# A change to a kernel

A Trainium2 kernel in raw Bass. Each change is traced through the code before it is run; then its result is given, and at the end why.

## The reference

~~~python
import numpy as np
import jax
import jax.numpy as jnp
def _softmax(x, axis=-1):
    return jax.nn.softmax(x, axis=axis)
def _gelu(x):
    return jax.nn.gelu(x, approximate=True)
def _silu(x):
    return jax.nn.silu(x)
def _sigmoid(x):
    return jax.nn.sigmoid(x)
def _layernorm(x, axis=-1, eps=1e-05):
    m = jnp.mean(x, axis=axis, keepdims=True)
    v = jnp.var(x, axis=axis, keepdims=True)
    return (x - m) / jnp.sqrt(v + eps)
def _scatter_add(tgt, idx, src, axis=0):
    return tgt.at[idx].add(src)
def _segment_sum(src, seg, n):
    return jax.ops.segment_sum(src, seg, n)
kernel_name = 'mk_adj_resnorm_d2_adj_r2_045291'
def setup_inputs(seed: int=0):
    np.random.seed(seed)
    _w = jnp.asarray
    def _rec_inputs():
        import jax
        import jax.numpy as jnp
        _gk = jax.random.key(seed)
        x = -8.776e-05 + 1 * jax.random.normal(jax.random.fold_in(_gk, 1), (10000, 128), jnp.float32)
        _a = jax.random.bernoulli(jax.random.fold_in(_gk, 2), 0.0002, (10000, 10000))
        _a = jnp.logical_or(_a, jnp.eye(10000, dtype=bool))
        _af = _a.astype(jnp.float32)
        _af = _af * jax.random.uniform(jax.random.fold_in(_gk, 3), (10000, 10000), jnp.float32, 0.05, 1)
        adj = _af
        return (x, adj)
    x, adj = _rec_inputs()
    def _L0_gnn_setup():
        import jax, jax.numpy as jnp
        import numpy as np
        N_USER = 10000
        N_ITEM = 10000
        HID = 128
        key = jax.random.key(seed)
        k1, k2, k3, k4, k5, k6, k7 = jax.random.split(key, 7)
        scale = 1.0 / np.sqrt(HID)
        return {'user_feat': jax.random.normal(k1, (N_USER, HID), dtype=jnp.float32), 'item_feat': jax.random.normal(k2, (N_ITEM, HID), dtype=jnp.float32), 'adj': jax.random.uniform(k3, (N_USER, N_ITEM), dtype=jnp.float32), 'W_item': jax.random.uniform(k4, (HID, HID), dtype=jnp.float32, minval=-scale, maxval=scale), 'b_item': jax.random.uniform(k5, (HID,), dtype=jnp.float32, minval=-scale, maxval=scale), 'W_user': jax.random.uniform(k6, (HID, HID), dtype=jnp.float32, minval=-scale, maxval=scale), 'b_user': jax.random.uniform(k7, (HID,), dtype=jnp.float32, minval=-scale, maxval=scale)}
    _L0_gnn_all = _L0_gnn_setup()
    _L0_gnn_in = {k: v for k, v in _L0_gnn_all.items() if k in ('item_feat', 'W_item', 'b_item', 'W_user', 'b_user')}
    del _L0_gnn_all
    def _L1_gnn_setup():
        import jax, jax.numpy as jnp
        import numpy as np
        N = 4096
        F_IN = 128
        F_OUT = 128
        key = jax.random.key(seed)
        k1, k2, k3 = jax.random.split(key, 3)
        H = jax.random.normal(k1, (N, F_IN), dtype=jnp.float32)
        A_tilde = jax.random.uniform(k2, (N, N), dtype=jnp.float32)
        limit = np.sqrt(6.0 / (F_IN + F_OUT)).astype(np.float32)
        W = jax.random.uniform(k3, (F_IN, F_OUT), dtype=jnp.float32, minval=-limit, maxval=limit)
        return {'H': H, 'A_tilde': A_tilde, 'W': W}
    _L1_gnn_all = _L1_gnn_setup()
    _L1_gnn_in = {k: v for k, v in _L1_gnn_all.items() if k in ('W',)}
    del _L1_gnn_all
    return {'x': x, 'adj': adj, 'L0_gnn_item_feat': _L0_gnn_in['item_feat'], 'L0_gnn_W_item': _L0_gnn_in['W_item'], 'L0_gnn_b_item': _L0_gnn_in['b_item'], 'L0_gnn_W_user': _L0_gnn_in['W_user'], 'L0_gnn_b_user': _L0_gnn_in['b_user'], 'L1_gnn_W': _L1_gnn_in['W']}
def reference(x, adj, L0_gnn_item_feat, L0_gnn_W_item, L0_gnn_b_item, L0_gnn_W_user, L0_gnn_b_user, L1_gnn_W):
    import jax
    import jax.numpy as jnp
    def _L0_gnn_ref(user_feat, item_feat, adj, W_item, b_item, W_user, b_user):
        import jax, jax.numpy as jnp
        import numpy as np
        N_USER = 10000
        N_ITEM = 10000
        HID = 128
        h = item_feat @ W_item.T + b_item
        b = user_feat @ W_user.T + b_user
        return jax.nn.relu(adj @ h + b)
    def _L1_gnn_ref(H, A_tilde, W):
        import jax, jax.numpy as jnp
        import numpy as np
        N = 4096
        F_IN = 128
        F_OUT = 128
        d_inv_sqrt = jnp.sum(A_tilde, axis=1) ** (-0.5)
        A_norm = d_inv_sqrt[:, None] * A_tilde * d_inv_sqrt[None, :]
        H_next = A_norm @ H @ W
        return jax.nn.relu(H_next)
    x = _layernorm(x + _L0_gnn_ref(x, L0_gnn_item_feat, adj, L0_gnn_W_item, L0_gnn_b_item, L0_gnn_W_user, L0_gnn_b_user), axis=-1)
    x = _layernorm(x + _L1_gnn_ref(x, adj, L1_gnn_W), axis=-1)
    return x
_drawn_inputs = setup_inputs
def setup_inputs(seed=0):
    import zlib
    import numpy as np
    out = dict(_drawn_inputs(seed))
    spreads = {}
    factors = {}
    for name, (base, spread) in spreads.items():
        noise = np.random.default_rng([zlib.crc32(name.encode()), seed]).standard_normal(out[name].shape)
        drawn = base * np.exp(spread * noise) if base else spread * noise
        out[name] = jnp.asarray(drawn.astype(out[name].dtype))
    for name, factor in factors.items():
        out[name] = (out[name] * factor).astype(out[name].dtype)
    return out
~~~

## The kernel

This version passes the check below. Parts that the changes do not touch are left out, as marked.

~~~python
from contextlib import ExitStack
import concourse.bass as bass
from concourse import mybir
P = 128
F32 = mybir.dt.float32
BF16 = mybir.dt.bfloat16
U32 = mybir.dt.uint32
I32 = mybir.dt.int32
ALU = mybir.AluOpType
ACT = mybir.ActivationFunctionType
AX_X = mybir.AxisListType.X
EPS = 1e-5
GROUP = 4
NB = 20
PIECES = 4
SLOTS = 16
CH = 3
RING = 4
# ... lines 19 to 22 left out
def gnn_kernel(nc, x, adj, item, W_item, b_item, W_user, b_user, W1, out):
    N, D = x.shape
    assert D == P
    NT = -(-N // P)
    TAIL0 = N - P
    NFULL = N // P
    REST = N - NFULL * P
    PAIRS = (NT - 1) // 2
    assert NT == 2 * PAIRS + 1 and 0 < REST
    C = D + 1
    CW = N // NB
    HALF = CW // 2
    BPP = NB // PIECES
    PW = N // PIECES
    NE = CH * P
    OWN = (CH - 1) * P
    GROUPS = -(-NT // GROUP)
    RING2 = 2 * GROUP
    NF = 2 + SLOTS
    assert CW * NB == N and NB % PIECES == 0 and NB <= 24 and CW <= 512
    x1_dram = nc.dram_tensor("x1_scratch", (N, D), F32, kind="Internal").ap()
    y_dram = nc.dram_tensor("y_scratch", (N, D), F32, kind="Internal").ap()
    adj_flat = adj.rearrange("a (b o) -> (a b) o", o=1)
    with ExitStack() as ctx:
# ... lines 47 to 50 left out
        def sem(name):
            return ctx.enter_context(nc.semaphore(name))
        adj_rows = [sb(f"adj_rows{b}", [P, N]) for b in range(2)]
        feat = sb("feat", [P, NT, C])
        xall = feat[:, :, 0:D]
        signs = [sb(f"signs{p}", [P, PW], BF16) for p in range(PIECES)]
        sgn = [sb(f"sgn{b}", [P, PIECES]) for b in range(2)]
        pow2 = sb("pow2", [P, NB, P], BF16)
        ident = sb("ident", [P, P])
        before = sb("before", [P, P])
# ... lines 61 to 78 left out
        sgnsum = sb("sgnsum", [P, 1])
        bad = sb("bad", [P, 1])
# ... lines 81 to 85 left out
        code = sb("code", [P, CH])
        col = sb("col", [P, CH])
        jix = [sb(f"jix{b}", [P, CH], U32) for b in range(RING)]
        rel = [sb(f"rel{b}", [P, CH], U32) for b in range(RING)]
        vix = [sb(f"vix{b}", [P, CH], U32) for b in range(RING)]
        tile_base = [sb(f"tile_base{b}", [P, CH], U32) for b in range(RING)]
# ... lines 92 to 100 left out
        rall = sb("rall", [P, NT * CH])
        vall = sb("vall", [P, NT * CH])
        valid = sb("valid", [P, NT * CH])
        vraw = [sb(f"vraw{b}", [P, CH]) for b in range(RING)]
        G = [sb(f"G{b}", [P, CH + 1, P]) for b in range(RING)]
        M = [sb(f"M{b}", [P, CH + 1, P]) for b in range(2)]
        diag = sb("diag", [P, NT])
        row_key = sb("row_key", [P, NT])
        all_found = sb("all_found", [P, 1])
        listed = sb("listed", [P, 1])
# ... lines 111 to 121 left out
        dinv = sb("dinv", [P, NT])
# ... lines 123 to 131 left out
        psM = bank[0:2]
# ... lines 133 to 135 left out
        psF4 = psF[:, 0:CH * NF].rearrange("p (q f) -> p q f", f=NF)
        s_zero = sem("zeros_set")
# ... lines 138 to 140 left out
        s_x = sem("x_landed")
        s_wT = sem("weights_transposed")
        s_wTc = sem("weightsT_copied")
        s_adj = [[sem(f"adj_landed{b}{p}") for p in range(PIECES)] for b in range(2)]
        s_sign = [sem(f"signs_written{p}") for p in range(PIECES)]
        s_fold = [sem(f"signs_folded{p}") for p in range(PIECES)]
        s_mread = [sem(f"masks_read{b}") for b in range(2)]
        s_find = sem("find_steps")
        s_codes = sem("row_codes_ready")
        s_small = sem("offsets_ready")
        s_ent = sem("entry_steps")
# ... lines 152 to 157 stand in the diff
        s_own = [sem(f"own_rows_landed{b}") for b in range(RING)]
        s_diag = sem("diagonal_landed")
        s_val = sem("values_masked")
        s_M = sem("scatter_ready")
        s_xs = sem("x_tile_copied")
        s_xt = sem("x_transposed")
        s_xTc = sem("xT_copied")
# ... lines 165 to 172 left out
        s_yst = [sem(f"y_stored{b}") for b in range(2)]
# ... lines 174 to 179 left out
        s2_G = [sem(f"y_rows_gathered{b}") for b in range(RING)]
        s2_own = [sem(f"own_y_rows_landed{b}") for b in range(RING)]
# ... lines 182 to 193 left out
        s2_ost = [sem(f"out_stored{b}") for b in range(2)]
        GB = 4
        widths = [P] * NFULL + [REST]
        groups = [list(range(g, min(g + GB, NT))) for g in range(0, NT, GB)]
# ... lines 198 to 201 left out
        blkT = [G[b][:, :, :].rearrange("p a b -> p (a b)") for b in range(2)]
# ... lines 203 to 217 left out
        L = [dict(
            adj=[sem(f"d_adj_landed{l}{b}") for b in range(2)],
# ... lines 220 to 233 left out
        def tiles(eng, body):
            for b in range(2):
                body(b, 0, b, b * P)
            with eng.Fori(1, PAIRS) as k:
                for b in range(2):
                    body(2 * k + b, k, b, k * (2 * P) + b * P)
            body(NT - 1, PAIRS, 0, TAIL0)
        def stage(k, b, lag):
# ... lines 242 to 249 stand in the diff
            kk = k + (b - lag) // RING2
            p = (b - lag) % RING2
            return RING2 * kk + p, 2 * kk + p // RING, p % RING, 4 * kk + p // 2, p % 2, kk, p // GROUP
        def iterations(eng, body, lag, ring=RING):
            head = -(-lag // ring)
            for i in range(head * ring):
                body(i // ring, i % ring)
            with eng.Fori(head, NT // ring) as k:
                for b in range(ring):
# ... lines 259 to 275 stand in the diff
            sp.dma_start(W1sb[:, :], W1).then_inc(s_w, 16)
            sp.wait_ge(s_const, NCONST)
            sp.dma_start(bias2[0:1, 0:D], b_item.rearrange("(a n) -> a n", a=1)).then_inc(s_w, 16)
            sp.dma_start(bias2[1:2, 0:D], b_user.rearrange("(a n) -> a n", a=1)).then_inc(s_w, 16)
# ... lines 280 to 290 stand in the diff
                sp.wait_ge(s_yst[0], 16 * (PAIRS + 1))
                sp.wait_ge(s_yst[1], 16 * PAIRS)
                def own_y(k, b):
# ... lines 294 to 300 stand in the diff
                sp.dma_start(iv, item[0:NFULL * P, :].rearrange("(b p) d -> p b d", p=P)).then_inc(d_item, 16)
                sp.dma_start(adj_rows[0][0:REST, 0:D], item[NFULL * P:N, :]).then_inc(d_item, 16)
                for l in range(2):
                    S = L[l]
                    if l == 0:
                        sp.wait_ge(d_it, NT)
                    else:
                        for b, n in ((0, PAIRS + 1), (1, PAIRS)):
                            sp.wait_ge(d_yst[b], 16 * n)
                            sp.wait_ge(d_x1st[b], 16 * n)
                        sp.dma_start(feat[:, 0:NFULL, 0:D],
                                     y_dram[0:NFULL * P, :].rearrange("(b p) d -> p b d", p=P)).then_inc(d_y2, 16)
                        sp.dma_start(feat[0:REST, NFULL, 0:D], y_dram[NFULL * P:N, :]).then_inc(d_y2, 16)
                    def tile(t, k, b, r0):
                        sp.wait_ge(S["tile"][b], k)
                        sp.dma_start(adj_rows[b][:, :], adj[bass.ds(r0, P), :]).then_inc(S["adj"][b], 16)
                        src = x if l == 0 else x1_dram
                        sp.dma_start(xin[b], src[bass.ds(r0, P), :]).then_inc(S["xin"][b], 16)
                    tiles(sp, tile)
        @block.gpsimd
        def _(pool):
            pool.memset(ident[:, :], 0.0).then_inc(s_zero, 1)
            pool.memset(shift[:, :], 0.0).then_inc(s_zero, 1)
# ... lines 324 to 329 stand in the diff
            for b in range(RING):
                pool.memset(tile_base[b][:, :], b * P * N).then_inc(s_zero, 1)
            pool.iota(iota_i[:, :], [[1, NE]], base=0, channel_multiplier=0).then_inc(s_zero, 1)
            pool.wait_ge(s_zero, NZERO)
            pool.affine_select(out=ident[:, :], in_=ident[:, :], compare_op=ALU.not_equal, fill=1.0,
                               base=0, pattern=[[-1, P]], channel_multiplier=1).then_inc(s_const, 1)
            pool.affine_select(out=shift[:, :], in_=shift[:, :], compare_op=ALU.not_equal, fill=1.0,
                               base=1, pattern=[[-1, P]], channel_multiplier=1).then_inc(s_const, 1)
            pool.affine_select(out=before[:, :], in_=before[:, :], compare_op=ALU.is_gt, fill=0.0,
                               base=0, pattern=[[1, P]], channel_multiplier=-1).then_inc(s_const, 1)
# ... lines 340 to 359 stand in the diff
                    for q in range(CH):
                        pool.indirect_dma_start(vraw[pp][:, q:q + 1], None, adj_flat,
                                                bass.IndirectOffsetOnAxis(ap=vix[pp][:, q:q + 1], axis=0)
                                                ).then_inc(s_vg[pp], 16)
                    for q in range(CH):
                        pool.indirect_dma_start(G[pp][:, q, :], None, item,
                                                bass.IndirectOffsetOnAxis(ap=jix[pp][:, q:q + 1], axis=0)
# ... lines 367 to 370 left out
            with pool.If(faults == 0):
                pool.wait_ge(s_yst[0], 16 * (PAIRS + 1))
                pool.wait_ge(s_yst[1], 16 * PAIRS)
                def gather_y(k, b):
                    t, _, pp, _, _, _, g2 = stage2(k, b, 0)
                    if live(t):
                        pool.wait_ge(s2_agg, t - (RING - 1) if not isinstance(t, int) else max(t - (RING - 1), 0))
                        pool.wait_ge(s2_jix, t + 1)
                        pool.wait_ge(s2_turn, t)
                        pool.tensor_tensor(vix[pp][:, :], ring_step[:, :], ring_step[:, :], ALU.add).then_inc(s2_turn, 1)
                        if pp == 0:
                            pool.indirect_dma_start(Gs[g2][:, :], None, y_dram,
                                                    bass.IndirectOffsetOnAxis(ap=jixs[g2][:, 0:1], axis=0)
                                                    ).then_inc(s2_Gs[g2], 16)
                        for q in range(CH - 1):
                            pool.indirect_dma_start(G[pp][:, q, :], None, y_dram,
                                                    bass.IndirectOffsetOnAxis(ap=jix[pp][:, q:q + 1], axis=0)
                                                    ).then_inc(s2_G[pp], 16)
                iterations(pool, gather_y, LAG2, RING2)
            with pool.Else():
                pool.wait_ge(s_yst[0], 16 * (PAIRS + 1))
                pool.wait_ge(s_yst[1], 16 * PAIRS)
                pool.memset(feat[:, :, D:C], 1.0).then_inc(d_ones, 1)
                def store1(t, k, b, r0):
                    pool.wait_ge(L[0]["tile"][b], k + 1)
                    if r0 is TAIL0:
                        pool.wait_ge(d_x1st[1], 16 * PAIRS)
                        pool.wait_ge(d_yst[1], 16 * PAIRS)
                    pool.dma_start(x1_dram[bass.ds(r0, P), :], x1d[b]).then_inc(d_x1st[b], 16)
                    pool.dma_start(y_dram[bass.ds(r0, P), :], y[b][:, :]).then_inc(d_yst[b], 16)
                tiles(pool, store1)
                def store2(t, k, b, r0):
                    pool.wait_ge(L[1]["tile"][b], k + 1)
                    if r0 is TAIL0:
                        pool.wait_ge(d_ost[1], 16 * PAIRS)
                    pool.dma_start(out[bass.ds(r0, P), :], x1d[b]).then_inc(d_ost[b], 16)
                tiles(pool, store2)
                pool.wait_ge(d_ost[0], 16 * (PAIRS + 1))
                pool.wait_ge(d_ost[1], 16 * PAIRS)
        @block.tensor
        def _(pe):
            pe.wait_ge(s_w, 80)
            pe.wait_ge(s_const, NCONST)
            for i, ps_w in enumerate((psX, psZ)):
                nc.tensor.transpose(ps_w[:, 0:P], w_raw[:, i, :], ident[:, :]).then_inc(s_wT, 1)
# ... lines 416 to 426 stand in the diff
                t0, _, _, k0, p0 = stage(k, b, 0)
                t2, _, _, _, p2_2 = stage(k, b, 2)
                t, kk, pp, c2, p2 = stage(k, b, 5)
                if live(t2):
                    pe.wait_ge(s_codes, t2 + 1)
                    nc.tensor.matmul(psS[:, 0:1], before[:, :], rowcodes[p2_2][:, 0:1], start=True, stop=True)
                    nc.tensor.matmul(psS[:, 1:2], shift[:, :], rowcodes[p2_2][:, 0:1], start=True, stop=True)
# ... lines 434 to 439 left out
                if live(t2):
                    pe.wait_ge(s_steps, t2 + 1)
                    for q in range(CH):
                        last = nc.tensor.matmul(psF4[:, q, :], steps_m[:, q * P:(q + 1) * P], fields[p2_2][:, :],
                                                start=True, stop=True)
                    last.then_inc(s_fld, 1)
                if live(t):
# ... lines 447 to 449 left out
                    pe.wait_ge(s_own[pp], 16 * (kk + 1))
                    pe.wait_ge(s_G[pp], 16 * CH * (kk + 1))
                    for q in range(CH + 1):
                        nc.tensor.matmul(psA[:, 0:P], G[pp][:, q, :], M[p2][:, q, :],
                                         start=(q == 0), stop=(q == CH))
                    for q in range(CH + 1):
                        last = nc.tensor.matmul(psA[0:1, P:2 * P], ones_col[:, :], M[p2][:, q, :],
                                                start=(q == 0), stop=(q == CH))
                    last.then_inc(s_agg, 1)
# ... lines 459 to 470 left out
            nc.tensor.matmul(psS[0:1, 0:1], bad[:, :], ones_col[:, :], start=True, stop=True).then_inc(s_flagp, 1)
            pe.wait_ge(s_flag, 1)
            faults = pe.value_load(flag[0:1, 0:1], min_val=0, max_val=1 << 20)
            with pe.If(faults == 0):
                def body2(k, b):
                    t, kk, pp, c2, p2, kg, g2 = stage2(k, b, 4)
                    if live(t):
# ... lines 478 to 481 left out
                        pe.wait_ge(s2_own[pp], 16 * (kk + 1))
                        pe.wait_ge(s2_aggc, t - 1 if not isinstance(t, int) else max(t - 1, 0))
                        rows = [G[pp][:, q, :] for q in range(CH - 1)] + [Gs[g2][:, :], G[pp][:, CH, :]]
                        for q in range(CH + 1):
                            last = nc.tensor.matmul(psA2[p2][:, 0:P], rows[q], M[p2][:, q, :],
                                                    start=(q == 0), stop=(q == CH))
                        last.then_inc(s2_agg, 1)
                    t, kk, pp, c2, p2 = stage2(k, b, 5)[0:5]
                    if live(t):
                        pe.wait_ge(s2_aggc, t + 1)
                        pe.wait_ge(s2_var, t - 1 if not isinstance(t, int) else max(t - 1, 0))
# ... lines 493 to 495 left out
            with pe.Else():
# ... lines 497 to 499 left out
                def h_block(b, src, w):
                    pe.wait_ge(d_itc, b)
                    nc.tensor.transpose(psM[0][:, 0:w], src, ident[0:w, 0:w]).then_inc(d_it, 1)
# ... lines 503 to 506 left out
                for b in range(NFULL):
                    h_block(b, adj_rows[1][:, b * D:(b + 1) * D], P)
                h_block(NFULL, adj_rows[0][0:REST, 0:D], REST)
                pe.wait_ge(d_hc, NT)
                for l in range(2):
# ... lines 512 to 514 left out
                    def tile(t, k, b, r0):
                        pe.wait_ge(S["adj"][b], 16 * (k + 1))
# ... lines 517 to 519 left out
                        def transposes(g):
                            e = g % 2
                            pe.wait_ge(S["cp"][e], t * HG + g // 2)
                            for i, c in enumerate(groups[g]):
                                w = widths[c]
                                last = nc.tensor.transpose(psM[e][0:w, i * P:(i + 1) * P],
                                                           adj_rows[b][:, c * P:c * P + w], ident[:, :])
                            last.then_inc(S["tr"][e], 1)
                        def products(g):
# ... lines 529 to 532 left out
                            for i, c in enumerate(groups[g]):
                                w = widths[c]
                                last = nc.tensor.matmul(psZ[:, 0:C], blkT[e][0:w, i * P:(i + 1) * P], feat[0:w, c, :],
                                                        start=(c == 0), stop=(l == 1 and c == NT - 1))
                            last.then_inc(S["mm"][e], 1)
# ... lines 538 to 545 left out
                            nc.tensor.matmul(psZ[:, 0:D], pick[:, 1, :], bias2[:, 0:D], start=False, stop=True).then_inc(S["acc"], 1)
                        else:
                            pe.wait_ge(S["steps"], t * 5 + 1)
                            nc.tensor.transpose(psX[:, 0:P], zs[:, :], ident[:, :]).then_inc(S["xt"], 1)
                            pe.wait_ge(S["xtc"], t + 1)
                            nc.tensor.matmul(psW[:, 0:D], xT[:, :], W1sb[:, :], start=True, stop=True).then_inc(S["zm"], 1)
                    tiles(pe, tile)
# ... lines 553 to 569 stand in the diff
                nc.scalar.copy(dst[:, :], ps_w[:, 0:P]).then_inc(s_wTc, 1)
            def body(k, b):
                t0, _, _, k0, p0 = stage(k, b, 0)
                first = isinstance(t0, int) and t0 == 0
                if live(t0) and not first:
                    sign(t0, k0, p0, (0, 1))
                t, kk, pp, c2, p2 = stage(k, b, 5)
                if live(t):
                    if isinstance(t, int) and t == 0:
                        act.wait_ge(s_x, 32)
                    act.wait_ge(s_wTc, 2)
                    act.wait_ge(s_xt, t)
                    nc.scalar.copy(xs[:, :], xall[:, t, :]).then_inc(s_xs, 1)
# ... lines 583 to 591 left out
                if live(t0) and not first:
                    sign(t0, k0, p0, (3,))
                t, kk, pp, c2, p2 = stage(k, b, 6)
                if live(t):
                    act.wait_ge(s_ep2, t - 1 if not isinstance(t, int) else max(t - 1, 0))
                    act.wait_ge(s_var, t + 1)
                    nc.scalar.activation(sq[p2][:, :], mv[p2][:, 1:3], ACT.Sqrt).then_inc(s_std, 1)
# ... lines 599 to 611 stand in the diff
            act.wait_ge(s_flag, 1)
            faults = act.value_load(flag[0:1, 0:1], min_val=0, max_val=1 << 20)
            with act.If(faults == 0):
                def body2(k, b):
                    t, kk, pp, c2, p2 = stage2(k, b, 2)[0:5]
                    if live(t):
                        act.wait_ge(s2_agg, t - 1 if not isinstance(t, int) else max(t - 1, 0))
                        nc.scalar.activation(M[p2][:, CH, :], ident[:, :], ACT.Copy,
                                             scale=diag[:, bass.ds(t, 1)]).then_inc(s2_diag, 1)
                    t, kk, pp, c2, p2 = stage2(k, b, 4)[0:5]
                    if live(t):
                        act.wait_ge(s2_z, t - 1 if not isinstance(t, int) else max(t - 1, 0))
                        act.wait_ge(s2_agg, t + 1)
                        nc.scalar.copy(aggT2[p2][:, :], psA2[p2][:, 0:P]).then_inc(s2_aggc, 1)
# ... lines 626 to 634 stand in the diff
                        act.wait_ge(s2_var, t + 1)
                        nc.scalar.activation(sq[p2][:, 0:1], mv[p2][:, 1:2], ACT.Sqrt).then_inc(s2_std, 1)
                iterations(act, body2, LAG2, RING2)
                act.wait_ge(s2_ost[0], 16 * (PAIRS + 1))
                act.wait_ge(s2_ost[1], 16 * PAIRS)
            with act.Else():
                for b in range(NT):
# ... lines 642 to 644 left out
                    nc.scalar.copy(xT[:, 0:w], psM[0][:, 0:w]).then_inc(d_itc, 1)
                for l in range(2):
                    S = L[l]
                    def tile(t, k, b, r0):
# ... lines 649 to 654 left out
                        for g in range(0, NG, 2):
                            act.wait_ge(S["tr"][0], t * HG + g // 2 + 1)
                            act.wait_ge(S["mm"][0], t * HG + g // 2)
                            nc.scalar.copy(blkT[0], psM[0][:, :]).then_inc(S["cp"][0], 1)
# ... lines 659 to 665 left out
        def _(dve):
            def linker(semaphore, base):
                n = [base]
                def link(ins):
                    ins.then_inc(semaphore, 1)
                    n[0] = n[0] + 1
                    dve.wait_ge(semaphore, n[0])
                return link
            dve.wait_ge(s_zero, NZERO)
            dve.wait_ge(s_const, NCONST)
            dve.wait_ge(s_diag, 32)
            nc.vector.memset(bad[:, :], 0.0)
            nc.vector.memset(most[:, :], 0.0)
            nc.vector.memset(spill[0][:, :], 0.0)
            nc.vector.memset(jall[:, NT * CH:], 0.0)
            nc.vector.tensor_copy(entry_pos[:, :], entry_no[:, :])
            nc.vector.memset(halves[:, 0:8], -float(127 * CW - 1))
            nc.vector.memset(halves[:, 8:16], -float(127 * CW - 1 - HALF))
            nc.vector.tensor_copy(iota_e[:, :], iota_i[:, :]).then_inc(s_cst2, 1)
            nc.vector.tensor_tensor(delta[:, :], ident[:, :], shift[:, :], ALU.subtract).then_inc(s_cst2, 1)
            for blk in range(NB):
                last = nc.vector.tensor_scalar(pow2[:, blk, :], ident[:, :], float(2 ** blk), None, ALU.mult)
            last.then_inc(s_cst2, 1)
            for b in range(2):
                last = nc.vector.tensor_scalar(fields[b][:, 0:1], entry_no[:, 0:1], 1.0, None, ALU.min)
            last.then_inc(s_cst2, 1)
# ... lines 692 to 697 stand in the diff
                nc.vector.max(top[p2][:, 0:8], m[:, 0:HALF])
                link(nc.vector.max(top[p2][:, 8:16], m[:, HALF:CW]))
                nc.vector.tensor_scalar(masks3[:, 0, :], top[p2][:, :], 0.0, None, ALU.max)
                nc.vector.max_index(cidx[:, 0:8], top[p2][:, 0:8], m[:, 0:HALF])
                nc.vector.max_index(cidx[:, 8:16], top[p2][:, 8:16], m[:, HALF:CW]).then_inc(s_mread[p2], 1)
                dve.wait_ge(s_mread[p2], c2 + 1)
                for lv in range(2):
                    link(nc.vector.tensor_scalar(high[:, :].bitcast(I32), masks3[:, lv, :].bitcast(I32), EXP_MASK,
                                                 None, ALU.bitwise_and))
                    link(nc.vector.tensor_tensor(masks3[:, lv + 1, :], masks3[:, lv, :], high[:, :], ALU.subtract))
                link(nc.vector.tensor_scalar(expo[:, :, :], masks3[:, :, :].bitcast(I32), 23, None,
                                             ALU.logical_shift_right))
                link(nc.vector.tensor_tensor(cbase[:, :], cidx[:, :], halves[:, :], ALU.add))
                link(nc.vector.scalar_tensor_tensor(out=keys[:, :, :], in0=expo[:, :, :], scalar=float(CW),
                                                    in1=cbase[:, :].unsqueeze(1).to_broadcast([P, 3, SLOTS]),
                                                    op0=ALU.mult, op1=ALU.add))
                link(nc.vector.tensor_scalar(junk48[:, :, :], keys[:, :, :], 0.0, None, ALU.is_gt, ALU.add,
                                             accum_out=all_found[:, :]))
                link(nc.vector.scalar_tensor_tensor(out=keys[:, :, :], in0=keys[:, :, :],
                                                    scalar=row_key[:, bass.ds(t, 1)], in1=keys[:, :, :],
                                                    op0=ALU.not_equal, op1=ALU.mult))
                nc.vector.tensor_reduce(sgnsum[:, :], sgn[p2][:, :], AX_X, ALU.add)
                link(nc.vector.max(picked[:, 0:8], keys[:, :, :]))
                nc.vector.tensor_scalar(rowcodes[p2][:, 1:9], picked[:, 0:8], 0.0, None, ALU.max)
                link(nc.vector.match_replace(keys2[:, :, :], picked[:, 0:8], keys[:, :, :], LOW))
                nc.vector.scalar_tensor_tensor(out=bad[:, :], in0=lowest[:, :], scalar=0.0, in1=bad[:, :],
                                               op0=ALU.is_lt, op1=ALU.add)
                link(nc.vector.max(picked[:, 8:16], keys2[:, :, :]))
# ... lines 726 to 738 stand in the diff
                                        valid[:, bass.ds(t * CH, CH)], ALU.mult).then_inc(s_val, 1)
                dve.wait_ge(s_val, t + 1)
                dve.wait_ge(s_agg, t - 1 if not isinstance(t, int) else max(t - 1, 0))
                nc.vector.tensor_scalar(M[p2][:, CH, :], ident[:, :], diag[:, bass.ds(t, 1)], None, ALU.mult)
                for q in range(CH):
                    last = nc.vector.tensor_scalar(M[p2][:, q, :], iota_e[:, 0:P], rall[:, bass.ds(t * CH + q, 1)],
                                                   vall[:, bass.ds(t * CH + q, 1)], ALU.is_equal, ALU.mult)
                last.then_inc(s_M, 1)
            def row_steps(t, kk, pp, c2, p2):
                link = linker(s_ent, t * 10)
# ... lines 749 to 756 left out
                link(nc.vector.tensor_scalar(over[:, :], psS[:, NF:NF + 1], -float(OWN), 0.0, ALU.add, ALU.max))
                link(nc.vector.tensor_tensor(spill[pp + 1][:, :], spill[pp][:, :], over[:, :], ALU.add))
                link(nc.vector.tensor_tensor(most[:, :], most[:, :], spill[pp + 1][:, :], ALU.max))
            def entries(t, kk, pp, c2, p2):
                link = linker(s_ent, t * 10 + 3)
                dve.wait_ge(s_fld, t + 1)
                link(nc.vector.tensor_tensor(slot[:, :], entry_pos[:, :], psF4[:, :, 1], ALU.subtract))
                link(nc.vector.tensor_tensor(hit[:, :, :], slot[:, :].unsqueeze(2).to_broadcast([P, CH, SLOTS]),
                                             iota_e[:, 0:SLOTS].unsqueeze(1).to_broadcast([P, CH, SLOTS]),
                                             ALU.is_equal))
                link(nc.vector.tensor_tensor(hit[:, :, :], hit[:, :, :], psF4[:, :, 2:NF], ALU.mult))
                link(nc.vector.tensor_reduce(code[:, :], hit[:, :, :], AX_X, ALU.add))
                link(nc.vector.scalar_tensor_tensor(out=code[:, CH - 1:CH], in0=entry_pos[:, CH - 1:CH],
                                                    scalar=float(OWN), in1=code[:, CH - 1:CH],
                                                    op0=ALU.is_ge, op1=ALU.mult))
                link(nc.vector.tensor_scalar(col[:, :], code[:, :], -1.0, 0.0, ALU.add, ALU.max))
                nc.vector.tensor_scalar(valid[:, bass.ds(t * CH, CH)], code[:, :], 1.0, None, ALU.min)
                nc.vector.tensor_copy(rall[:, bass.ds(t * CH, CH)], psF4[:, :, 0])
# ... lines 775 to 781 stand in the diff
                link = linker(s_ep1, t * 3)
                dve.wait_ge(s_z, t + 1)
                link(nc.vector.scalar_tensor_tensor(out=res[p2][:, :], in0=psZ[:, 0:D], scalar=0.0,
                                                    in1=xall[:, t, :], op0=ALU.max, op1=ALU.add))
                link(nc.vector.bn_stats(stats[:, :], res[p2][:, :]))
                nc.vector.tensor_copy(mv[p2][:, 2:3], psZ[:, D:C])
                link(nc.vector.bn_aggr(mv[p2][:, 0:2], stats[:, :]))
                nc.vector.tensor_scalar_add(mv[p2][:, 1:2], mv[p2][:, 1:2], EPS).then_inc(s_var, 1)
            def norm(t, kk, pp, c2, p2):
                link = linker(s_fin2, t * 2)
                dve.wait_ge(s_std, t + 1)
                link(nc.vector.reciprocal(rs[p2][:, :], sq[p2][:, :]))
                nc.vector.tensor_copy(dinv[:, bass.ds(t, 1)], rs[p2][:, 1:2]).then_inc(s_ep2, 1)
                link(nc.vector.tensor_scalar(xall[:, t, :], res[p2][:, :], mv[p2][:, 0:1], rs[p2][:, 0:1],
                                             ALU.subtract, ALU.mult))
                dve.wait_ge(s_yst[p2], 16 * c2)
                nc.vector.tensor_scalar(y[p2][:, :], xall[:, t, :], rs[p2][:, 1:2], None, ALU.mult).then_inc(s_y[p2], 1)
# ... lines 799 to 814 left out
            nc.vector.scalar_tensor_tensor(out=bad[:, :], in0=most[:, :], scalar=float(P), in1=bad[:, :],
                                           op0=ALU.is_gt, op1=ALU.add).then_inc(s_fin, 1)
# ... lines 817 to 820 left out
            with dve.If(faults == 0):
                dve.wait_ge(s_yst[0], 16 * (PAIRS + 1))
                dve.wait_ge(s_yst[1], 16 * PAIRS)
                nc.vector.tensor_reduce(jshared[:, :], jall[:, :].rearrange("p (g j q) -> p g q j", j=GROUP,
                                                                            q=CH)[:, :, CH - 1, :],
                                        AX_X, ALU.add).then_inc(s2_prep, 1)
                dve.wait_ge(s2_prep, 1)
                def body2(k, b):
                    t, kk, pp, c2, p2, kg, g2 = stage2(k, b, 0)
                    if live(t):
                        if pp == 0:
                            dve.wait_ge(s2_Gs[g2], 16 * kg)
                            nc.vector.tensor_copy(jixs[g2][:, :], jshared[:, bass.ds(t // GROUP if isinstance(t, int)
                                                                                     else 2 * kg + g2, 1)])
                        dve.wait_ge(s2_G[pp], 16 * (CH - 1) * kk)
                        nc.vector.tensor_copy(jix[pp][:, 0:CH - 1],
                                              jall[:, bass.ds(t * CH, CH - 1)]).then_inc(s2_jix, 1)
# ... lines 838 to 840 left out
                    def scatter2(q):
                        if live(t):
                            if q == 0:
                                dve.wait_ge(s2_agg, t - 1 if not isinstance(t, int) else max(t - 1, 0))
                            ins = nc.vector.tensor_scalar(M[p2][:, q, :], iota_e[:, 0:P],
                                                          rall[:, bass.ds(t * CH + q, 1)],
                                                          vall[:, bass.ds(t * CH + q, 1)], ALU.is_equal, ALU.mult)
                            if q == CH - 1:
                                ins.then_inc(s2_M, 1)
                    if live(r):
                        dve.wait_ge(s2_z, r + 1)
                        nc.vector.tensor_scalar(zs[:, :], psZ2[r2][:, 0:D], dinv[:, bass.ds(r, 1)], 0.0,
                                                ALU.mult, ALU.max).then_inc(s2_ep1, 1)
                    scatter2(0)
                    if live(r):
                        dve.wait_ge(s2_ep1, r * 4 + 1)
                        nc.vector.tensor_tensor(res[r2][:, :], xall[:, r, :], zs[:, :], ALU.add).then_inc(s2_ep1, 1)
# ... lines 858 to 864 left out
                    if live(n):
                        dve.wait_ge(s2_ost[n2], 16 * nc2)
# ... lines 867 to 878 left out
            with dve.Else():
                dve.wait_ge(s_yst[0], 16 * (PAIRS + 1))
                dve.wait_ge(s_yst[1], 16 * PAIRS)
                for i in range(2):
                    last = nc.vector.tensor_copy(pick[:, i, :], ident[0:2, i:i + 1].to_broadcast([2, P]))
                last.then_inc(d_sel, 1)
                for b in range(NT):
# ... lines 886 to 888 left out
                for l in range(2):
                    S = L[l]
                    if l == 1:
                        dve.wait_ge(d_x1st[0], 16 * (PAIRS + 1))
                        dve.wait_ge(d_x1st[1], 16 * PAIRS)
                    def tile(t, k, b, r0):
                        for g in range(1, NG, 2):
                            dve.wait_ge(S["tr"][1], t * HG + g // 2 + 1)
                            dve.wait_ge(S["mm"][1], t * HG + g // 2)
                            nc.vector.tensor_copy(blkT[1], psM[1][:, :]).then_inc(S["cp"][1], 1)
# ... lines 899 to 903 left out
                        if l == 0:
                            dve.wait_ge(S["acc"], t + 1)
                            chain(nc.vector.scalar_tensor_tensor(out=resd, in0=psZ[:, 0:D], scalar=0.0,
                                                                 in1=xin[b], op0=ALU.max, op1=ALU.add))
                        else:
                            dve.wait_ge(S["mm"][1], (t + 1) * HG)
                            chain(nc.vector.tensor_scalar(zs[:, :], psZ[:, 0:D], dinv[:, bass.ds(t, 1)], None, ALU.mult))
                            dve.wait_ge(S["zm"], t + 1)
                            dve.wait_ge(S["xin"][b], 16 * (k + 1))
                            chain(nc.vector.scalar_tensor_tensor(out=resd, in0=psW[:, 0:D], scalar=0.0,
                                                                 in1=xin[b], op0=ALU.max, op1=ALU.add))
# ... lines 915 to 923 left out
                        if l == 0:
                            dve.wait_ge(d_x1st[b], 16 * k)
                            dve.wait_ge(d_yst[b], 16 * k)
                            nc.vector.tensor_copy(dinv[:, bass.ds(t, 1)], rs[0][:, 1:2])
# ... lines 928 to 936 left out
_INS = ['x', 'adj', 'L0_gnn_item_feat', 'L0_gnn_W_item', 'L0_gnn_b_item', 'L0_gnn_W_user', 'L0_gnn_b_user', 'L1_gnn_W']
# ... lines 938 to 955 left out
~~~

## The check

Each version is built for the chip and then run in the instruction-level simulator with its race detector on. The run must end, and the outputs must be finite and agree with the reference within bounds. A version can fail by a data race, a semaphore race, a deadlock, NaN or inf, wrong values, a read of memory that it has not written, or a refusal by the build. The simulator fills memory that was never written with NaN and refuses most reads of bytes that still belong to an earlier tile. The race detector takes semaphore waits and drains, with what follows from them, as order. Queue order serves between TensorE's matmuls and transposes, except in the row-tile case below; on another engine it does not order a compute instruction's write after an earlier compute instruction's read, whatever the distance. It also counts as data races, when nothing orders them, two engines on one PSUM bank and 32-partition quadrant, reads included; two matmuls from different row tiles of one tiling mode into one bank and quadrant; and two Pool instructions in which different Q7 cores both read or both write the same 16 partitions, the cores being counted from each operand's start partition. A wait on an engine's compute instruction covers its earlier compute instructions. Most reads of SBUF or PSUM bytes last written under another tensor's name are refused, padding included.

## Change 1, to the kernel above

~~~diff
--- before.py
+++ after.py
@@ -152,6 +152,7 @@
         s_steps = sem("row_steps_ready")
         s_fld = sem("entry_fields_ready")
         s_idx = sem("indices_ready")
+        s_last = sem("last_tile_rows_bounded")
         s_vix = sem("value_indices_ready")
         s_vg = [sem(f"values_gathered{b}") for b in range(RING)]
         s_G = [sem(f"rows_gathered{b}") for b in range(RING)]
@@ -242,8 +243,10 @@
             kk = k + (b - lag) // RING
             pp = (b - lag) % RING
             return RING * kk + pp, kk, pp, 2 * kk + pp // 2, pp % 2
-        def row0(t):
-            return min(t * P, TAIL0) if isinstance(t, int) else t * P
+        def rows(t):
+            return bass.ds(t * P, height(t))
+        def height(t):
+            return REST if isinstance(t, int) and t == NT - 1 else P
         def live(t):
             return not isinstance(t, int) or 0 <= t < NT
         def stage2(k, b, lag):
@@ -259,17 +262,17 @@
                     body(k, b)
             for i in range(NT // ring * ring, NT + lag):
                 body(i // ring, i % ring)
-        NZERO = 9 + RING
+        NZERO = 11 + RING
         NCONST = 6
         NCST2 = 4
         block = ctx.enter_context(nc.Block())
         @block.sync
         def _(sp):
-            def load(k, b, r0):
+            def load(k, b, r0, n=P):
                 for p in range(PIECES):
                     sp.wait_ge(s_sign[p], 2 * k + b - 1 if not isinstance(k, int) or k else 0)
-                    sp.dma_start(adj_rows[b][:, p * PW:(p + 1) * PW],
-                                 adj[bass.ds(r0, P), p * PW:(p + 1) * PW]).then_inc(s_adj[b][p], 16)
+                    sp.dma_start(adj_rows[b][0:n, p * PW:(p + 1) * PW],
+                                 adj[bass.ds(r0, n), p * PW:(p + 1) * PW]).then_inc(s_adj[b][p], 16)
             load(0, 0, 0)
             sp.dma_start(w_raw[:, 0, :], W_item).then_inc(s_w, 16)
             sp.dma_start(w_raw[:, 1, :], W_user).then_inc(s_w, 16)
@@ -280,11 +283,11 @@
             load(0, 1, P)
             sp.dma_start(xall[:, 0:NFULL, :],
                          x[0:NFULL * P, :].rearrange("(b p) d -> p b d", p=P)).then_inc(s_x, 16)
-            sp.dma_start(xall[:, NFULL, :], x[TAIL0:N, :]).then_inc(s_x, 16)
+            sp.dma_start(xall[0:REST, NFULL, :], x[NFULL * P:N, :]).then_inc(s_x, 16)
             with sp.Fori(1, PAIRS) as k:
                 for b in range(2):
                     load(k, b, k * (2 * P) + b * P)
-            load(PAIRS, 0, TAIL0)
+            load(PAIRS, 0, NFULL * P, REST)
             sp.wait_ge(s_flag, 1)
             faults = sp.value_load(flag[0:1, 0:1], min_val=0, max_val=1 << 20)
             with sp.If(faults == 0):
@@ -294,7 +297,7 @@
                     t, kk, pp = stage2(k, b, 0)[0:3]
                     if live(t):
                         sp.wait_ge(s2_agg, t - (RING - 1) if not isinstance(t, int) else max(t - (RING - 1), 0))
-                        sp.dma_start(G[pp][:, CH, :], y_dram[bass.ds(row0(t), P), :]).then_inc(s2_own[pp], 16)
+                        sp.dma_start(G[pp][0:height(t), CH, :], y_dram[rows(t), :]).then_inc(s2_own[pp], 16)
                 iterations(sp, own_y, LAG2, RING2)
             with sp.Else():
                 iv = adj_rows[1][:, 0:NFULL * D].rearrange("p (b d) -> p b d", d=D)
@@ -324,6 +327,8 @@
             pool.memset(before[:, :], 1.0).then_inc(s_zero, 1)
             pool.memset(ones_col[:, :], 1.0).then_inc(s_zero, 1)
             pool.memset(ones_m[:, :], 1.0).then_inc(s_zero, 1)
+            pool.memset(diag[:, NFULL:NT], 1.0).then_inc(s_zero, 1)
+            pool.memset(xall[:, NFULL, :], 0.0).then_inc(s_zero, 1)
             pool.memset(rs2[:, :], 1.0).then_inc(s_zero, 1)
             pool.memset(bias2[:, :], 0.0).then_inc(s_zero, 1)
             pool.memset(ring_step[:, :], RING * P * N).then_inc(s_zero, 1)
@@ -340,20 +345,15 @@
             pool.memset(bias2[0:1, D:C], 1.0).then_inc(s_const, 1)
             pool.iota(entry_no[:, :], [[P, CH]], base=0, channel_multiplier=1,
                       allow_small_or_imprecise_dtypes=True).then_inc(s_const, 1)
-            pool.iota(row_key[:, 0:NFULL], [[P, NFULL]], base=1, channel_multiplier=1,
-                      allow_small_or_imprecise_dtypes=True)
-            pool.iota(row_key[:, NFULL:NT], [[P, 1]], base=TAIL0 + 1, channel_multiplier=1,
+            pool.iota(row_key[:, :], [[P, NT]], base=1, channel_multiplier=1,
                       allow_small_or_imprecise_dtypes=True).then_inc(s_const, 1)
             def gather(k, b):
                 t, kk, pp, c2, p2 = stage(k, b, 2)
                 if live(t):
                     pool.wait_ge(s_val, t - (RING - 1) if not isinstance(t, int) else max(t - (RING - 1), 0))
                     pool.wait_ge(s_idx, t + 1)
-                    if isinstance(t, int) and t == NT - 1:
-                        pool.memset(tile_base[pp][:, :], TAIL0 * N).then_inc(s_vix, 1)
-                        pool.wait_ge(s_vix, 2 * t + 1)
                     pool.tensor_tensor(vix[pp][:, :], rel[pp][:, :], tile_base[pp][:, :], ALU.add).then_inc(s_vix, 1)
-                    pool.wait_ge(s_vix, 2 * t + (2 if isinstance(t, int) and t == NT - 1 else 1))
+                    pool.wait_ge(s_vix, 2 * t + 1)
                     pool.wait_ge(s_agg, t - (RING - 1) if not isinstance(t, int) else max(t - (RING - 1), 0))
                     pool.tensor_tensor(tile_base[pp][:, :], tile_base[pp][:, :], ring_step[:, :],
                                        ALU.add).then_inc(s_vix, 1)
@@ -416,11 +416,12 @@
             pe.wait_ge(s_wTc, 2)
             pe.wait_ge(s_cst2, NCST2)
             def fold(t, pp, pieces):
+                n = height(t)
                 for p in pieces:
                     pe.wait_ge(s_sign[p], t + 1)
                     for j in range(BPP):
                         blk = p * BPP + j
-                        last = nc.tensor.matmul(psM[pp][:, 0:CW], pow2[:, blk, :], signs[p][:, j * CW:(j + 1) * CW],
+                        last = nc.tensor.matmul(psM[pp][:, 0:CW], pow2[0:n, blk, :], signs[p][0:n, j * CW:(j + 1) * CW],
                                                 start=(blk == 0), stop=(blk == NB - 1))
                     last.then_inc(s_fold[p], 1)
             def body(k, b):
@@ -553,17 +554,19 @@
         @block.scalar
         def _(act):
             def sign(t, k, b, pieces):
+                n = height(t)
                 for p in pieces:
                     act.wait_ge(s_adj[b][p], 16 * (k + 1))
                     if p == 0:
                         act.wait_ge(s_codes, t - 1 if not isinstance(t, int) else max(t - 1, 0))
                     act.wait_ge(s_fold[p], t)
-                    nc.scalar.activation(signs[p][:, :], adj_rows[b][:, p * PW:(p + 1) * PW], ACT.Sign,
-                                         accum_out=sgn[b][:, p:p + 1]).then_inc(s_sign[p], 1)
+                    nc.scalar.activation(signs[p][0:n, :], adj_rows[b][0:n, p * PW:(p + 1) * PW], ACT.Sign,
+                                         accum_out=sgn[b][0:n, p:p + 1]).then_inc(s_sign[p], 1)
             diag_view = adj_flat[0:(NFULL * P - 1) * (N + 1) + 1:N + 1, :].rearrange("(t p) o -> p (t o)", p=P)
             act.dma_start(diag[:, 0:NFULL], diag_view, allow_slow_non_contiguous=True).then_inc(s_diag, 16)
-            tail_view = adj_flat[TAIL0 * (N + 1):(N - 1) * (N + 1) + 1:N + 1, :]
-            act.dma_start(diag[:, NFULL:NT], tail_view, allow_slow_non_contiguous=True).then_inc(s_diag, 16)
+            tail_view = adj_flat[NFULL * P * (N + 1):(N - 1) * (N + 1) + 1:N + 1, :]
+            act.wait_ge(s_zero, NZERO)
+            act.dma_start(diag[0:REST, NFULL:NT], tail_view, allow_slow_non_contiguous=True).then_inc(s_diag, 16)
             sign(0, 0, 0, range(PIECES))
             for i, (dst, ps_w) in enumerate(((WiT, psX), (WuT, psZ))):
                 act.wait_ge(s_wT, i + 1)
@@ -599,13 +602,11 @@
                 t, kk, pp, c2, p2 = stage(k, b, 2)
                 if live(t):
                     act.wait_ge(s_agg, t - (RING - 1) if not isinstance(t, int) else max(t - (RING - 1), 0))
-                    act.dma_start(G[pp][:, CH, :], item[bass.ds(row0(t), P), :]).then_inc(s_own[pp], 16)
+                    act.dma_start(G[pp][0:height(t), CH, :], item[rows(t), :]).then_inc(s_own[pp], 16)
                 t, kk, pp, c2, p2 = stage(k, b, 7)
                 if live(t):
                     act.wait_ge(s_y[p2], c2 + 1)
-                    if isinstance(t, int) and t == NT - 1:
-                        act.wait_ge(s_yst[1], 16 * PAIRS)
-                    act.dma_start(y_dram[bass.ds(row0(t), P), :], y[p2][:, :]).then_inc(s_yst[p2], 16)
+                    act.dma_start(y_dram[rows(t), :], y[p2][0:height(t), :]).then_inc(s_yst[p2], 16)
             iterations(act, body, LAG)
             act.wait_ge(s_yst[0], 16 * (PAIRS + 1))
             act.wait_ge(s_yst[1], 16 * PAIRS)
@@ -626,9 +627,7 @@
                     t, kk, pp, c2, p2 = stage2(k, b, 7)[0:5]
                     if live(t):
                         act.wait_ge(s2_o[p2], c2 + 1)
-                        if isinstance(t, int) and t == NT - 1:
-                            act.wait_ge(s2_ost[1], 16 * PAIRS)
-                        act.dma_start(out[bass.ds(row0(t), P), :], y[p2][:, :]).then_inc(s2_ost[p2], 16)
+                        act.dma_start(out[rows(t), :], y[p2][0:height(t), :]).then_inc(s2_ost[p2], 16)
                     t, kk, pp, c2, p2 = stage2(k, b, 5)[0:5]
                     if live(t):
                         act.wait_ge(s2_n, t - 1 if not isinstance(t, int) else max(t - 1, 0))
@@ -692,6 +691,7 @@
             dve.wait_ge(s_cst2, NCST2)
             def find(t, kk, pp, c2, p2):
                 link = linker(s_find, t * 16)
+                n = height(t)
                 m = psM[p2][:, 0:CW]
                 dve.wait_ge(s_fold[PIECES - 1], t + 1)
                 nc.vector.tensor_reduce(lowest[:, :], m, AX_X, ALU.min)
@@ -726,13 +726,13 @@
                 nc.vector.tensor_scalar(rowcodes[p2][:, 9:1 + SLOTS], picked[:, 8:16], 0.0, None, ALU.max)
                 nc.vector.tensor_scalar(junk16[:, :], picked[:, :], 0.0, None, ALU.is_gt, ALU.add,
                                         accum_out=rowcodes[p2][:, 0:1]).then_inc(s_codes, 1)
-                link(nc.vector.scalar_tensor_tensor(out=bad[:, :], in0=sgnsum[:, :], scalar=all_found[:, :],
-                                                    in1=bad[:, :], op0=ALU.not_equal, op1=ALU.add))
+                link(nc.vector.scalar_tensor_tensor(out=bad[0:n, :], in0=sgnsum[0:n, :], scalar=all_found[0:n, :],
+                                                    in1=bad[0:n, :], op0=ALU.not_equal, op1=ALU.add))
                 dve.wait_ge(s_codes, t + 1)
                 link(nc.vector.scalar_tensor_tensor(out=listed[:, :], in0=diag[:, bass.ds(t, 1)], scalar=0.0,
                                                     in1=rowcodes[p2][:, 0:1], op0=ALU.is_gt, op1=ALU.add))
-                link(nc.vector.scalar_tensor_tensor(out=bad[:, :], in0=listed[:, :], scalar=all_found[:, :],
-                                                    in1=bad[:, :], op0=ALU.not_equal, op1=ALU.add))
+                link(nc.vector.scalar_tensor_tensor(out=bad[0:n, :], in0=listed[0:n, :], scalar=all_found[0:n, :],
+                                                    in1=bad[0:n, :], op0=ALU.not_equal, op1=ALU.add))
             def scatter(t, kk, pp, c2, p2):
                 dve.wait_ge(s_vg[pp], 16 * CH * (kk + 1))
                 nc.vector.tensor_tensor(vall[:, bass.ds(t * CH, CH)], vraw[pp][:, :],
@@ -775,7 +775,14 @@
                 nc.vector.tensor_copy(jall[:, bass.ds(t * CH, CH)], col[:, :])
                 dve.wait_ge(s_G[pp], 16 * CH * kk)
                 link(nc.vector.tensor_copy(jix[pp][:, :], col[:, :]))
-                nc.vector.scalar_tensor_tensor(out=rel[pp][:, :], in0=psF4[:, :, 0], scalar=float(N),
+                entry_row = psF4[:, :, 0]
+                if height(t) < P:
+                    dve.wait_ge(s_ent, t * 10 + 10)
+                    entry_row = code[:, :]
+                    nc.vector.tensor_scalar(code[:, :], psF4[:, :, 0], float(REST - 1), None,
+                                            ALU.min).then_inc(s_last, 1)
+                    dve.wait_ge(s_last, 1)
+                nc.vector.scalar_tensor_tensor(out=rel[pp][:, :], in0=entry_row, scalar=float(N),
                                                in1=col[:, :], op0=ALU.mult, op1=ALU.add).then_inc(s_idx, 1)
                 dve.wait_ge(s_idx, t + 1)
             def residual(t, kk, pp, c2, p2):
~~~

### Trace

**Step 1. Hunks in order.**
- New semaphore `s_last`.
- `row0` gives way to `rows(t)` and `height(t)`. With N=10000: NT=79, NFULL=78, REST=16, PAIRS=39, TAIL0=9872.
- `NZERO` goes from 9+RING to 11+RING.
- `load` takes a height; the last load is 16 rows at 9984.
- The x tail goes to `xall[0:16, 78, :]`.
- `own_y` writes `G[pp][0:16, CH, :]` for the last tile.
- Pool memsets `diag[:, 78:79]` to 1 and `xall[:, 78, :]` to 0.
- One iota fills `row_key`; the `tile_base` reset and its extra `s_vix` increment go.
- `fold` contracts n partitions; `sign` works on n rows; the diagonal tail is 16 elements behind a wait.
- Own, y and out transfers use n rows; two tail waits go.
- `find` limits two `bad` updates to n rows.
- `entries` clamps the row for the last tile.

**Step 2. Does `height` see the last tile as an integer?** `iterations` runs `Fori(head, NT // ring)` and then Python `range(NT // ring * ring, NT + lag)`. With ring 4 the register loop covers steps below 76; with ring 8, below 72. Tile 78 at lag 0 is i=78, and at lag 7 is i=85, both Python integers. Inside `Fori`, t is a register value and cannot reach 78, so P is right there. In `pe` `body2`, `rows = [...]` is local to that function and never called, so the new helper is not disturbed.

**Step 3. Semaphore totals.** The printed `s_zero` increments are ident, shift, before, ones_col, ones_m, diag, xall, rs2, bias2, ring_step (10), four `tile_base` and `iota_i`: 15 = 11+4. For `s_const`: three selects, bias2, entry_no, row_key make 6, as before.

**Step 4. Do the memsets race with the DMAs on top of them?** ACT has `act.wait_ge(s_zero, NZERO)` before writing `diag[0:REST, NFULL:NT]`, and the earlier diagonal DMA covers other columns. SP passes `sp.wait_ge(s_const, NCONST)` before the x loads, and those increments follow Pool's `pool.wait_ge(s_zero, NZERO)`. Both overwrites are ordered. Pool's early memsets wait on nothing from ACT, so the new wait cannot close a cycle.

**Step 5. `tail_view`.** It starts at 9984*10001, ends at 9999*10001+1 with step 10001: 16 elements, matching `[16, 1]`. The last element is 99,999,999, in bounds.

**Step 6. Fold with 16 partitions.** `pow2[0:16, blk, :]` is [16,128] and `signs[p][0:16, ...]` is [16,500]. The output has 128 partitions; columns 16 to 127 of those weight rows are zero, so `psM[0]` rows 16+ are written as exact zeros, and `start=(blk == 0)` covers all four quadrants. Do two row tiles meet in this bank? All 20 matmuls of tile 78 start at partition 0 with the same height. The previous user of the bank is tile 76: `sign` waits `s_codes` at 77 for piece 0, which needs that tile's reads done, and PE waits `s_sign`. The bank is handed over by semaphores.

**Step 7. `find` on the empty rows.** Rows 16+ hold 0: exponent 0, keys equal `cidx` minus about 127*CW, negative. Ordinary rows hold mostly zeros too, so repeated zeros in `max_index` are not a new kind of input. The counts and codes clamp to 0. `sgn[0]` rows 16+ still hold tile 76's accumulations, so `sgnsum` is finite there, and the two `bad` updates use only `[0:n]`. The `lowest` test sees 0 and adds nothing. For real rows, `row_key` is 1+78*128+p, matching global row 9984+p. So `bad` stays clean.

**Step 8. Entries past the last real one.** Every row from 16 up has the same offset E (the tile's total). The left-out lines build `steps_m`; from `fields[:,0] = min(entry_no,1)` the row counts to 127 for positions ≥ E. Unclamped, rel would be 127*10000 above base 99,840,000, outside adj. The clamp gives at most 15*10000+9999, so the index is at most 99,999,999. For positions below E the row is already below 16, so the clamp changes nothing real. `rall` keeps 127, but row 127's codes are 0, so `valid` and `vall` are 0.

**Step 9. Is reusing `code` ordered?** Earlier readers of `code` are its own in-place update (linked), `col` (linked) and `valid` (not linked). The later `link(... jix ...)` waits on a subsequent DVE instruction, which covers `valid`. Links: base t*10+3 plus slot, hit, hit, code, code, col, jix = 7, so `s_ent` reaches t*10+10, exactly the explicit wait. The write then increments `s_last` to 1 and is waited on before `rel` reads it. `s_last` fires once because only tile 78 enters the branch. The instruction has one PSUM input and an fp32 SBUF output; the next one's two SBUF inputs both start at partition 0. The Trainium skill warns that same-engine read-after-write needs a semaphore, and `dve.wait_ge(s_last, 1)` supplies it.

**Step 10. `tile_base` without the reset.** Slot 2 starts at 2*1,280,000 and is stepped by 5,120,000 after tiles 2, 6, ..., 74, 19 times: 99,840,000 = 9984*10000. The Trainium skill states that a GPSIMD all-32-bit-integer tensor add is exact, so 2^24 does not matter. `s_vix` holds 156 before tile 78, and `2 * t + 1` = 157 is met by its vix add. The reads at 78 follow tile 74's add through the waits of tiles 75 to 77.

**Step 11. Stale rows of G.** Tile 78 uses pp=2; rows 16+ of `G[2][:, CH, :]` hold tile 74's own rows, same tensor, finite. They meet `M[:, CH, :]`, diagonal 1 from the memset. Thus the padded rows get degree 1, a finite aggregate, finite residual with x=0, and reciprocals of positive roots. Contamination of real output columns? Column r<16 of M is zero at rows 16+ of the diagonal block, so finite stale data contributes 0. Phase two repeats this with y rows: 78 % 8 = 6, pp=2, again prefilled by tile 74. No NaN enters.

**Step 12. Stores and removed waits.** y and out now write rows 9984 to 9999, disjoint from tile 77's 9856 to 9983, so the two tail waits had only the old overlap to guard. `s_yst[0]` still gets 40 completions and `[1]` 39. The dense path keeps TAIL0 and its own waits.

**Step 13. Weighing.** No fault was found. The riskiest new access is the padded entries' gather from `adj_flat`, kept in bounds by `float(REST - 1), None, ALU.min` with its `s_last` wait; next is the full-height read of the partly refilled G slot, covered by tile 74's rows. Left-out `steps_m` code is the chief uncertainty. The forecast is a pass.

Verdict before the run: it passes the check (chance of passing: 87 in 100).

### Result

The version passed the check.

## Why change 1 passed

A near version produced NaN or inf:

~~~text
NonfiniteError: rs0 has 112 nonfinite elements, 87.5%
~~~

From that version to this one:

~~~diff
--- before.py
+++ after.py
@@ -328,5 +328,5 @@
             pool.memset(ones_col[:, :], 1.0).then_inc(s_zero, 1)
             pool.memset(ones_m[:, :], 1.0).then_inc(s_zero, 1)
-            pool.memset(diag[:, NFULL:NT], 0.0).then_inc(s_zero, 1)
+            pool.memset(diag[:, NFULL:NT], 1.0).then_inc(s_zero, 1)
             pool.memset(xall[:, NFULL, :], 0.0).then_inc(s_zero, 1)
             pool.memset(rs2[:, :], 1.0).then_inc(s_zero, 1)
@@ -732,6 +732,6 @@
                 link(nc.vector.scalar_tensor_tensor(out=listed[:, :], in0=diag[:, bass.ds(t, 1)], scalar=0.0,
                                                     in1=rowcodes[p2][:, 0:1], op0=ALU.is_gt, op1=ALU.add))
-                link(nc.vector.scalar_tensor_tensor(out=bad[:, :], in0=listed[:, :], scalar=all_found[:, :],
-                                                    in1=bad[:, :], op0=ALU.not_equal, op1=ALU.add))
+                link(nc.vector.scalar_tensor_tensor(out=bad[0:n, :], in0=listed[0:n, :], scalar=all_found[0:n, :],
+                                                    in1=bad[0:n, :], op0=ALU.not_equal, op1=ALU.add))
             def scatter(t, kk, pp, c2, p2):
                 dve.wait_ge(s_vg[pp], 16 * CH * (kk + 1))
~~~

It holds because the last tile, t=78, still computes on all 128 partitions while only 16 rows (9984 to 9999) are real, and the 112 padded rows are given a harmless value. `pool.memset(diag[:, NFULL:NT], 1.0)` puts 1 on their diagonal. `scatter` copies it into `M[p2][:, CH, :]`; the filler entries that name a padded row have `valid` 0, so the column sum that becomes `mv[p2][:, 2:3]` is 1.

The near version wrote 0.0 there. The degree was then 0, `ACT.Sqrt` gave 0, and `nc.vector.reciprocal(rs[p2][:, :], sq[p2][:, :])` gave inf. The message fits: `rs0` is p2=0, which is tile 78's buffer, and 112 is 128 − 16. 87.5% is 112 of 128, likely the single degree column.

The 1 needs the second difference. On padded rows `listed` is 1 + 0 while `all_found` is 0, so a full-height comparison would raise `bad` and turn the run to the `Else` path (not run). `bad[0:n, :]` with n=16 keeps those rows out of the fault count.

The old kernel had no padded rows: its last tile began at `TAIL0`, 9872, with 128 real rows.

The deciding rule comes from the code and the message: a reciprocal over unused partitions needs a nonzero operand there when a later instruction reads its result on those partitions, as `dinv` and `y` do here.

On a chip. No chip run of this version is shown, and a pass in the simulator leaves that open.

The trace in hindsight. The forecast was right. Step 11 decided it: the padded rows "get degree 1", so the reciprocals are of positive roots; the near run shows 112 nonfinite elements in `rs0` when that 1 is 0. Recounted: 15 zero increments, seven links to t*10+10, 19 additions reaching 99,840,000, 157 on `s_vix`. Step 7 noted that the updates stop at n but not that the 1 in `diag` makes the second one necessary. Step 8 leaned on left-out `steps_m` code for the count to 127; the pass settles, for this input, that the gather stays in bounds. Step 11's stale `G` rows are settled as finite.

To carry over. When a tail tile is shortened but later stages still run at full height, follow the padding value of each buffer through every reciprocal and every fault count that reads all partitions: here the same filler had to be nonzero for one and excluded from the other.
